# A change to a kernel

A Trainium2 kernel in raw Bass. Each change is traced through the code before it is run; then its result is given, and at the end why.

## The inputs

From the reference program:

~~~python
kernel_name = 'mk_adj_resnorm_d2_adj_r2_83e2f4'
~~~

The reference program's inputs, by name, type and shape:

~~~text
x: float32 [16, 512, 384]
adj: float32 [16, 512, 512]
L0_gnn_wq: float32 [384, 384]
L0_gnn_bq: float32 [384]
L0_gnn_wk: float32 [384, 384]
L0_gnn_bk: float32 [384]
L0_gnn_wv: float32 [384, 384]
L0_gnn_bv: float32 [384]
L0_gnn_wo: float32 [384, 384]
L0_gnn_bo: float32 [384]
L0_gnn_w1: float32 [384, 1536]
L0_gnn_b1: float32 [1536]
L0_gnn_w2: float32 [1536, 384]
L0_gnn_b2: float32 [384]
L0_gnn_alpha1: float32 [384]
L0_gnn_gamma1: float32 [384]
L0_gnn_alpha2: float32 [384]
L0_gnn_gamma2: float32 [384]
L1_gnn_Wq: float32 [384, 384]
L1_gnn_Wk: float32 [384, 384]
L1_gnn_Wv: float32 [384, 384]
L1_gnn_bv: float32 [384]
L1_gnn_Wo: float32 [384, 384]
L1_gnn_bo: float32 [384]
~~~

## The kernel

This version passes the check below. Parts that the changes do not touch are left out, as marked.

~~~python
from contextlib import ExitStack
import concourse.bass as bass
from concourse import mybir
P = 128
ALU = mybir.AluOpType
ACT = mybir.ActivationFunctionType
AX = mybir.AxisListType
F32 = mybir.dt.float32
F32R = mybir.dt.float32r
RMS_EPS = 1e-6
LN_EPS = 1e-5
class Layer:
    def __init__(self, name, heads, dim, passes, adj_factor, rms, guard):
        self.name, self.H, self.dh, self.passes = name, heads, dim, passes
        self.adj_factor, self.rms, self.guard = adj_factor, rms, guard
        D = heads * dim
        self.rows = 2 * dim if passes == 2 else 4 * dim
        self.lo_at = 64 if dim > 32 else 32
        self.per_tile = 2 if dim > 32 else 4
        self.row_step = P // self.per_tile
        self.NT = heads // self.per_tile
        self.v_halves_added = passes == 2
        self.wo_pieces = [(h // self.per_tile, (h % self.per_tile) * self.row_step, dim, h * dim) for h in range(heads)]
        self.tile_dims = P // heads if passes == 2 else dim
        self.tile_heads = P // self.tile_dims
# ... lines 26 to 28 left out
        else:
            self.q_to = [(0, 0, 0), (0, 0, dim), (1, 0, 2 * dim), (1, 0, 3 * dim)]
            self.k_to = [(0, 1, 0), (1, 1, dim), (0, 1, 2 * dim), (1, 1, 3 * dim)]
        self.stacks = 1 + len({s for _, s, _ in self.k_to})
    def ctx_rows(self, head):
        row = (head % self.per_tile) * self.row_step
        return row, row + self.dh
def attention_layer(nc, L, x, adj, w, ident_d, out):
    B, N, D = x.shape
    H, dh, NT, M3, QT = L.H, L.dh, L.NT, D // P, N // P
# ... lines 39 to 52 stand in the diff
    with ExitStack() as ctx:
        def sb(name, shape, dt=F32):
            return ctx.enter_context(nc.sbuf_tensor(f"{L.name}_{name}", shape, dt))
        def sem(name):
            return ctx.enter_context(nc.semaphore(f"{L.name}_{name}"))
        wq_h, wk_h, wv_h = (sb(n, [P, M3, D], F32R) for n in ("wq_h", "wk_h", "wv_h"))
# ... lines 59 to 73 stand in the diff
            k_sum, head_mask = sb("k_sum", [P, M3]), sb("head_mask", [P, L.tile_heads])
# ... lines 75 to 87 stand in the diff
        spread, rstd = sb("spread", [P, QT]), sb("rstd", [P, QT])
        ring = ctx.enter_context(nc.psum_tensor(f"{L.name}_ring", [P, RING, N], F32))
        pt_ps = ctx.enter_context(nc.psum_tensor(f"{L.name}_pt_ps", [P, 2, QT, HALF * P], F32))
        pv_ps = ctx.enter_context(nc.psum_tensor(f"{L.name}_pv_ps", [P, N], F32))
        const_in, consts_set, w_hi, w_lo, bias_set = (sem(n) for n in ("const_in", "consts_set", "w_hi", "w_lo", "bias_set"))
        norm_begun, sum_begun = sem("norm_begun"), sem("sum_begun")
        x_loaded, adj_loaded, x_kept = sem("x_loaded"), sem("adj_loaded"), sem("x_kept")
        bank_full = sem("bank_full")
        xt_hi, xt_lo = sem("xt_hi"), sem("xt_lo")
        qk_hi, qk_lo = sem("qk_hi"), sem("qk_lo")
        q_copied, k_copied = sem("q_copied"), sem("k_copied")
        v_sum, v_hi, v_lo = sem("v_sum"), sem("v_hi"), sem("v_lo")
        k_summed, k_sum_hi, k_sum_split, score_sums, adj_summed, sums_tested = (
            sem(n) for n in ("k_summed", "k_sum_hi", "k_sum_split", "score_sums", "adj_summed", "sums_tested"))
        s_ready, p_exp, keep_ready, inv_ready, p_norm = (sem(n) for n in ("s_ready", "p_exp", "keep_ready", "inv_ready", "p_norm"))
        pt_full, pt_hi, pt_lo = sem("pt_full"), sem("pt_hi"), sem("pt_lo")
        pv_full, ctx_part, ctx_done = sem("pv_full"), sem("ctx_part"), sem("ctx_done")
        ctx_hi, ctx_lo_done = sem("ctx_hi"), sem("ctx_lo_done")
        y_bias, y_res, y_stat, spread_made, rstd_ready, y_scaled, y_ready, y_stored = (
            sem(n) for n in ("y_bias", "y_res", "y_stat", "spread_made", "rstd_ready", "y_scaled", "y_ready", "y_stored"))
        block = ctx.enter_context(nc.Block())
# ... lines 109 to 115 stand in the diff
        n_const = 3 + len(L.wo_pieces) + 3 + (4 if L.rms else 0) + (1 if L.guard else 0)
        halves = [("wq", wq_h, wq_l), ("wk", wk_h, wk_l), ("wv", wv_h, wv_l), ("wo", wo_h, wo_l)]
        x_t = x.rearrange("b (t p) d -> b p t d", p=P)
# ... lines 119 to 121 left out
        def _(sp):
            sp.wait_ge(consts_set, 1)
            for name in ("wq", "wk", "wv"):
# ... lines 125 to 131 stand in the diff
                sp.dma_start(head_mask[:], w["head_mask"]).then_inc(const_in, 16)
            if L.rms:
                sp.dma_start(bq[:], w["bq"]).then_inc(const_in, 16)
                sp.dma_start(bk[:], w["bk"]).then_inc(const_in, 16)
                sp.dma_start(al_row[:], w["alpha"]).then_inc(const_in, 16)
                sp.dma_start(ga_row[:], w["gamma"]).then_inc(const_in, 16)
# ... lines 138 to 144 stand in the diff
                        if L.tile_heads == H:
                            heads, d = slice(0, H), m * L.tile_dims
                        else:
                            heads, d = slice(m * L.tile_heads, (m + 1) * L.tile_heads), 0
                        for half, s, top in to:
# ... lines 150 to 168 stand in the diff
            batch(B - 1, False, True)
            sp.wait_ge(y_ready, B * QT)
            sp.dma_start(out_t[B - 1], y[:]).then_inc(y_stored, 16)
# ... lines 172 to 184 stand in the diff
            def batch(i, first):
                if not first:
                    pow_of(i - 1)
                for h in range(H):
                    for u in range(2):
                        pool.wait_ge(inv_ready, i * (2 * H) + (2 * h + u + 1))
                        if L.guard:
                            pool.wait_ge(keep_ready, i * (2 * H) + (2 * h + u + 1))
                        pool.sem_inc(norm_begun, 1)
                        for t in (2 * u, 2 * u + 1):
                            place = probs[:, (QT * h + t) % PR]
                            pool.tensor_scalar(out=place, in0=place,
                                               scalar1=row_inv[:, h % 2, t:t + 1],
                                               scalar2=row_keep[:, h % 2, t:t + 1] if L.guard else 1.0,
                                               op0=ALU.mult, op1=ALU.mult).then_inc(p_norm, 1)
                    if h == H // 2:
                        pool.wait_ge(x_kept, i * 16 + 16)
                        for t in range(QT):
                            pool.tensor_tensor(out=y[:, t], in0=y[:, t], in1=bo_row[:], op=ALU.add).then_inc(y_bias, 1)
# ... lines 204 to 206 left out
            pow_of(B - 1)
        def split_by_act(act):
            act.wait_ge(const_in, 16 * n_const)
            for name, hi, lo in halves:
                act.activation(hi[:], raw[name], ACT.Copy, scale=q_scale if name == "wq" else 1.0).then_inc(w_hi, 1)
        @block.scalar
        def _(act):
            split_by_act(act)
# ... lines 215 to 243 stand in the diff
                    if k >= PR:
                        act.wait_ge(pt_full, i * (2 * H) + ((k - PR) // 2 + 1))
                    act.activation(probs[:, k % PR], neg_s[:, k % NR], ACT.Exp, scale=-1.0,
                                   bias=neg_max[:, h % 2, t:t + 1],
                                   accum_out=row_sum[:, h % 2, t:t + 1]).then_inc(p_exp, 1)
                def pt_half(h, u):
                    act.wait_ge(pt_full, i * (2 * H) + (2 * h + u + 1))
                    if h:
                        act.wait_ge(pv_full, i * (2 * H) + (2 * h + u - 1))
# ... lines 253 to 260 stand in the diff
                    if 1 <= s <= H:
                        pt_half(s - 1, 0)
                    if s < H:
# ... lines 264 to 286 stand in the diff
                dve.wait_ge(w_hi, k + 1)
                dve.scalar_tensor_tensor(out=lo[:], in0=raw[name], scalar=q_scale if name == "wq" else 1.0,
# ... lines 289 to 294 stand in the diff
                    dve.tensor_scalar(out=spread[:], in0=mean_var[:, :, 1], scalar1=1.0 / D, scalar2=RMS_EPS,
                                      op0=ALU.mult, op1=ALU.add).then_inc(spread_made, 1)
                    dve.wait_ge(rstd_ready, i + 1)
                    for t in range(QT):
                        dve.scalar_tensor_tensor(out=y[:, t], in0=y[:, t], scalar=rstd[:, t:t + 1], in1=al_row[:],
                                                 op0=ALU.mult, op1=ALU.mult).then_inc(y_scaled, 1)
                    for t in range(QT):
                        dve.wait_ge(y_scaled, i * QT + (t + 1))
                        dve.tensor_tensor(out=y[:, t], in0=y[:, t], in1=ga_row[:], op=ALU.add).then_inc(y_ready, 1)
                else:
                    for t in range(QT):
                        dve.wait_ge(y_res, i * QT + (QT + t + 1))
                        dve.bn_stats(stat[:, t], y[:, t]).then_inc(y_stat, 1)
                    for t in range(QT):
                        dve.wait_ge(y_stat, i * QT + (t + 1))
                        dve.sem_inc(sum_begun, 1)
                        dve.bn_aggr(mean_var[:, t], stat[:, t]).then_inc(y_scaled, 1)
                    dve.wait_ge(y_scaled, i * QT + QT)
                    dve.tensor_scalar(out=spread[:], in0=mean_var[:, :, 1], scalar1=LN_EPS, scalar2=None,
                                      op0=ALU.add).then_inc(spread_made, 1)
                    dve.wait_ge(rstd_ready, i + 1)
# ... lines 316 to 350 stand in the diff
                    if t:
# ... lines 352 to 370 stand in the diff
                        dve.wait_ge(p_exp, i * (QT * H) + (k - NR + 1))
                    if L.guard and h >= 2:
                        dve.wait_ge(keep_ready, i * (2 * H) + (2 * (h - 2) + t // 2 + 1))
                    dve.sem_inc(sum_begun, 1)
                    dve.tensor_tensor_reduce(out=neg_s[:, k % NR], in0=ring[:, n % RING], in1=adj_sb[:, t],
                                             scale=-L.adj_factor, scalar=3.0e38, op0=ALU.add, op1=ALU.min,
                                             accum_out=neg_max[:, h % 2, t:t + 1]).then_inc(s_ready, 1)
                def inverses(h, u):
                    two = slice(2 * u, 2 * u + 2)
                    dve.wait_ge(p_exp, i * (QT * H) + (QT * h + 2 * u + 2))
                    if L.guard:
                        if h == 0 and u == 0:
                            dve.wait_ge(sums_tested, i * QT + QT)
                        dve.scalar_tensor_tensor(out=row_keep[:, h % 2, two], in0=neg_max[:, h % 2, two], scalar=0.0,
                                                 in1=sum_nonzero[:, two, h], op0=ALU.not_equal,
                                                 op1=ALU.max).then_inc(keep_ready, 1)
                    dve.reciprocal(row_inv[:, h % 2, two], row_sum[:, h % 2, two]).then_inc(inv_ready, 1)
                def pt_half(h, u):
                    cols = slice(u * HALF * P, (u + 1) * HALF * P)
                    dve.wait_ge(pt_hi, i * (2 * H) + (2 * h + u + 1))
                    dve.tensor_tensor(out=pt_l[:, :, cols], in0=pt_ps[:, u], in1=pt_h[:, :, cols],
# ... lines 392 to 402 stand in the diff
                        sum_scores(s + 1, 0)
                    if s + 1 < H:
                        sum_scores(s + 1, 1)
                    if 1 <= s <= H:
                        pt_half(s - 1, 0)
                    if s < H:
                        inverses(s, 0)
# ... lines 410 to 417 stand in the diff
                        pt_half(s - 1, 1)
                    if s + 1 < H:
# ... lines 420 to 505 stand in the diff
                        if not L.v_halves_added:
                            pe.matmul(to, v_hl[:, t, h, dh:2 * dh], pt_h[:, t, cols], start=False, stop=False)
                        last = pe.matmul(to, hi, pt_l[:, t, cols], start=False, stop=(t == QT - 1))
                    last.then_inc(pv_full, 1)
                def transposed(h, u):
# ... lines 511 to 513 left out
                    for c in range(QT):
                        for k in range(HALF):
                            last = pe.transpose(pt_ps[:, u, c, k * P:(k + 1) * P],
# ... lines 517 to 524 left out
                for s in range(H + 2):
# ... lines 526 to 530 left out
                        weigh(s - 2, 1)
                    if s + 1 < H:
# ... lines 533 to 553 stand in the diff
    M3, QT = D // P, N // P
    RING = 4
    LAG = 2
    R = M3 + FT
    with ExitStack() as ctx:
        def sb(name, shape, dt=F32):
            return ctx.enter_context(nc.sbuf_tensor(f"ff_{name}", shape, dt))
        def sem(name):
            return ctx.enter_context(nc.semaphore(f"ff_{name}"))
# ... lines 563 to 569 left out
        at_h, at_l = sb("at_h", [P, M3, N], F32R), sb("at_l", [P, M3, N], F32R)
# ... lines 571 to 575 left out
        ring = ctx.enter_context(nc.psum_tensor("ff_ring", [P, RING, N], F32))
        sums = ctx.enter_context(nc.psum_tensor("ff_sums", [P, QT, N], F32))
        const_in, consts_set, w_hi, w_lo = (sem(n) for n in ("const_in", "consts_set", "w_hi", "w_lo"))
        a_loaded, a_kept, x_loaded, x_gamma = (sem(n) for n in ("a_loaded", "a_kept", "x_loaded", "x_gamma"))
        bank_full, xt_hi, xt_lo, h_lin, h_mul, h_hi, h_lo = (
            sem(n) for n in ("bank_full", "xt_hi", "xt_lo", "h_lin", "h_mul", "h_hi", "h_lo"))
        down_done, sums_full = sem("down_done"), sem("sums_full")
        y_sum, y_res, y_square, y_scaled, y_mixed, y_stat, y_aggr, spread_made, rstd_ready, y_ready, y_stored = (
# ... lines 584 to 595 left out
            def batch(i, first, last):
                if not first:
                    sp.wait_ge(y_res, i * QT)
                sp.wait_ge(a_loaded, i * 16 + 16)
                sp.dma_start(a_res[:], a_in[:]).then_inc(a_kept, 16)
                if not last:
                    sp.wait_ge(bank_full, i * R + M3)
                    sp.wait_ge(a_kept, i * 16 + 16)
                    sp.dma_start(a_in[:], a_t[i + 1]).then_inc(a_loaded, 16)
                if not first:
                    sp.wait_ge(y_mixed, i * QT)
                sp.dma_start(x_res[:], x_t[i]).then_inc(x_loaded, 16)
                if not first:
                    sp.wait_ge(y_ready, i * QT)
                    sp.dma_start(out_t[i - 1], y[:]).then_inc(y_stored, 16)
# ... lines 611 to 652 left out
            def batch(i, first, last):
                for f in range(FT + 1):
                    if f < FT:
                        n = M3 + f
                        act.wait_ge(bank_full, i * R + (n + 1))
                        act.activation(tanh[:, f % 2], ring[:, n % RING], ACT.Tanh, scale=0.5, bias=b1_half[:, f:f + 1])
                        act.activation(lin[:, f % 2], ring[:, n % RING], ACT.Identity,
                                       bias=b1[:, f:f + 1]).then_inc(h_lin, 1)
                    if f:
                        g = f - 1
                        act.wait_ge(h_mul, i * FT + (g + 1))
                        if g >= 3:
                            act.wait_ge(down_done, i * (FT - 1) + (g - 2))
                        elif not first and g < 2:
                            act.wait_ge(down_done, i * (FT - 1) + (g - 1))
                        elif not first:
                            act.wait_ge(sums_full, i * QT)
                        act.activation(hid_h[:, g % 3], act_f[:, g % 2], ACT.Copy).then_inc(h_hi, 1)
                    if f == 3 and not first:
                        squares_of(i - 1)
                if not last:
                    x_transposed(i + 1)
# ... lines 675 to 733 left out
            def batch(i, first, second, last):
                for f in range(FT + 1):
                    if f < FT:
                        dve.wait_ge(h_lin, i * FT + (f + 1))
                        if f >= 2 or not first:
                            dve.wait_ge(h_lo, i * FT + (f - 1))
                        dve.scalar_tensor_tensor(out=act_f[:, f % 2], in0=tanh[:, f % 2], scalar=1.0, in1=lin[:, f % 2],
                                                 op0=ALU.add, op1=ALU.mult).then_inc(h_mul, 1)
                    if f:
                        g = f - 1
                        dve.wait_ge(h_hi, i * FT + (g + 1))
                        dve.tensor_tensor(out=hid_l[:, g % 3], in0=act_f[:, g % 2], in1=hid_h[:, g % 3],
                                          op=ALU.subtract).then_inc(h_lo, 1)
                    if not first and f < FT:
                        finish_part(i - 1, f, second)
                if not last:
                    x_transposed(i + 1)
                if not first:
                    finish_part(i - 1, FT, second)
                for t in range(QT):
                    if not first:
                        dve.wait_ge(y_res, i * QT - (QT - 1) + t)
                    dve.wait_ge(sums_full, i * QT + (t + 1))
                    dve.tensor_tensor(out=total[:, t], in0=sums[:, t, 0:D], in1=b2_row[:], op=ALU.add).then_inc(y_sum, 1)
# ... lines 758 to 817 left out
def build(nc, a, out, B, N, D):
# ... lines 819 to 827 left out
    attention_layer(nc, Layer("a1", 12, 32, 1, 2.0, False, True), x2, a["adj"],
                    dict({k: a[f"L1_gnn_{n}"] for k, n in (("wq", "Wq"), ("wk", "Wk"), ("wv", "Wv"), ("wo", "Wo"),
                                                           ("bv", "bv"), ("bo", "bo"))}, head_mask=a["head_mask"]),
                    a["ident"], out)
# ... lines 832 to 838 stand in the diff
    import numpy as _np
    import concourse.bacc as _bacc
# ... lines 841 to 843 left out
    inputs = dict(inputs, ident=_np.eye(P, dtype=_np.float32),
                  head_mask=_np.tile(_np.eye(4, dtype=_np.float32), (32, 1)))
    arrays, args = {}, {}
    for name, v in inputs.items():
        v = _np.asarray(v)
        if name in ROWS:
            v = _np.broadcast_to(v, (P, v.shape[0]))
        elif name in TRANSPOSED:
            v = v.T
        if name in BY_DIMENSION:
            v = _np.moveaxis(v.reshape(*v.shape[:-1], 8, 3, 16), -3, -1).reshape(v.shape)
        if name in BY_DIMENSION_1:
# ... lines 856 to 861 stand in the diff
    B, N, D = inputs["x"].shape
    out = nc.dram_tensor("out_0_dram", (B, N, D), _mybir.dt.float32, kind="ExternalOutput").ap()
    build(nc, args, out, B, N, D)
    r = _run(nc, [arrays], core_ids=[0])
    return r.results[0]["out_0_dram"]
~~~

## The check

Each version is built for the chip and then run in the instruction-level simulator with its race detector on. The run must end, and the outputs must be finite and agree with the reference within bounds. A version can fail by a data race, a semaphore race, a deadlock, NaN or inf, wrong values, a read of memory that it has not written, or a refusal by the build. The simulator fills memory that was never written with NaN and refuses most reads of bytes that still belong to an earlier tile.

## Change 1, to the kernel above

~~~diff
--- before.py
+++ after.py
@@ -39,14 +39,21 @@
     SCALE = (float(dh) ** -0.5) if L.rms else (float(D) ** -0.5)
     q_scale = SCALE / L.adj_factor
     HALF = QT // 2
-    XT, QK, VV, SS = 0, M3, M3 + 2 * M3, M3 + 2 * M3 + QT
-    OO = SS + QT * H
+    SS, XT = 0, QT * H
+    QK = XT + M3
+    VV = QK + 2 * M3
+    ZZ = VV + QT
+    OO = ZZ + (1 if L.guard else 0)
     R = OO + QT
+    AHEAD = OO - XT
     RING = 3
-    def prior(n):
-        if n >= RING:
-            return n - RING
-        return max(m for m in range(R) if m % RING == n) - R
+    def uses(i, n, last=False):
+        if isinstance(i, int) and i < 0:
+            return QT + (n - XT + 1)
+        return i * R + (R - XT) + n + 1 - (AHEAD if last and n >= XT else 0)
+    def prior(n, last):
+        here = [m for m in range(n) if m % RING == n % RING and not (last and XT <= m < OO)]
+        return here[-1] if here else max(m for m in range(R) if m % RING == n % RING) - R
     n_copies = [16 * len(to) for to in (L.q_to, L.k_to)]
     PR = 6
     NR = 5
@@ -59,15 +66,18 @@
         wq_l, wk_l, wv_l = (sb(n, [P, M3, D], F32R) for n in ("wq_l", "wk_l", "wv_l"))
         wo_h, wo_l = sb("wo_h", [P, NT, D], F32R), sb("wo_l", [P, NT, D], F32R)
         bq, bk = sb("bq", [P, M3]), sb("bk", [P, M3])
-        bv_row, bo_row = sb("bv_row", [P, D]), sb("bo_row", [P, D])
+        bo_row = sb("bo_row", [P, D])
+        bv_row = None if L.rms else sb("bv_row", [P, D])
+        bv_col = sb("bv_col", [dh, H]) if L.rms else None
         al_row, ga_row = (sb("al_row", [P, D]), sb("ga_row", [P, D])) if L.rms else (None, None)
         ident = sb("ident", [P, P])
         minus_half = sb("minus_half", [P, QT])
         adj_sb = sb("adj", [P, QT, N])
         x_in = sb("x_in", [P, QT, D])
-        at_h, at_l = sb("at_h", [P, 4, N], F32R), sb("at_l", [P, 4, N], F32R)
-        ctx_f = sb("ctx_f", [P, 4, N])
-        q_places = 2 if L.guard else 1
+        at_h, at_l = sb("at_h", [P, M3, N], F32R), sb("at_l", [P, M3, N], F32R)
+        ct_h, ct_l = sb("ct_h", [P, NT, N], F32R), sb("ct_l", [P, NT, N], F32R)
+        ctx_f = sb("ctx_f", [P, 2, N])
+        q_places = 3 if L.guard else 1
         q_half = sb("q_half", [P, q_places, 2, N], F32R)
         k_half = sb("k_half", [P, 2, N], F32R)
         if L.guard:
@@ -75,13 +85,12 @@
             k_sum_h, k_sum_l = (sb(n, [P, M3, L.tile_heads], F32R) for n in ("k_sum_h", "k_sum_l"))
             adj_sum, sum_nonzero = sb("adj_sum", [P, QT]), sb("sum_nonzero", [P, QT, H])
         stack = sb("stack", [P, L.stacks, H, N], F32R)
-        v_f = sb("v_f", [P, 2, D])
-        v_hl = sb("v_hl", [P, QT, H, 2 * L.lo_at], F32R)
+        v_f = None if L.rms else sb("v_f", [P, 2, D])
+        v_hl = sb("v_hl", [P, QT, H, L.lo_at + dh], F32R)
         probs = sb("probs", [P, PR, N])
         neg_s = sb("neg_s", [P, NR, N])
         neg_max, row_sum, row_inv, row_keep = (sb(n, [P, 2, QT]) for n in ("neg_max", "row_sum", "row_inv", "row_keep"))
         pt_h, pt_l = sb("pt_h", [P, QT, N], F32R), sb("pt_l", [P, QT, N], F32R)
-        ctx_lo = sb("ctx_lo", [dh, N])
         y = sb("y", [P, QT, D])
         stat = sb("stat", [P, QT, 6])
         mean_var = sb("mean_var", [P, QT, 2])
@@ -109,7 +118,7 @@
         def staged(ap, tiles):
             return ap.rearrange("p a b -> p (a b)")[:, 0:tiles * D].rearrange("p (a b) -> p a b", a=tiles)
         raw = {"wq": staged(probs[:, 0:3], M3), "wk": staged(probs[:, 3:6], M3), "wv": staged(y[:], M3),
-               "wo": staged(ctx_f[:], NT)}
+               "wo": staged(neg_s[:], NT)}
         by_head = lambda ap: ap.rearrange("p (h d) -> p h d", h=H)
         v_his = [v_hl[:, t, :, 0:dh] for t in range(QT)]
         v_los = [v_hl[:, t, :, L.lo_at:L.lo_at + dh] for t in range(QT)]
@@ -125,7 +134,7 @@
                 sp.dma_start(raw[name], w[name].rearrange("(t p) n -> p t n", p=P)).then_inc(const_in, 16)
             for tile, row, n, r0 in L.wo_pieces:
                 sp.dma_start(raw["wo"][row:row + n, tile, :], w["wo"][r0:r0 + n, :]).then_inc(const_in, 16)
-            sp.dma_start(bv_row[:], w["bv"]).then_inc(const_in, 16)
+            sp.dma_start(bv_col[:] if L.rms else bv_row[:], w["bv"]).then_inc(const_in, 16)
             sp.dma_start(bo_row[:], w["bo"]).then_inc(const_in, 16)
             sp.dma_start(ident[:], ident_d).then_inc(const_in, 16)
             if L.guard:
@@ -138,7 +147,7 @@
             sp.dma_start(x_in[:], x_t[0]).then_inc(x_loaded, 16)
             sp.dma_start(adj_sb[:], adj_t[0]).then_inc(adj_loaded, 16)
             sp.wait_ge(w_lo, len(halves))
-            def batch(i, first, last):
+            def to_stacks(i):
                 for m in range(M3):
                     for which, (to, done) in enumerate(((L.q_to, q_copied), (L.k_to, k_copied))):
                         sp.wait_ge(qk_lo, i * (2 * M3) + (2 * m + which + 1))
@@ -150,19 +159,19 @@
                             sp.dma_start(stack[top + d:top + d + L.tile_dims, s, heads, :].bitcast(F32),
                                          (k_half[:, half] if which else q_half[:, m % q_places, half]).bitcast(F32)
                                          ).then_inc(done, 16)
+            def batch(i, first, last):
                 if not first:
                     sp.wait_ge(y_ready, i * QT)
                     sp.dma_start(out_t[i - 1], y[:]).then_inc(y_stored, 16)
-                sp.wait_ge(x_loaded, i * 16 + 16)
-                if not first:
                     sp.wait_ge(y_stored, i * 16)
                 sp.dma_start(y[:], x_in[:]).then_inc(x_kept, 16)
                 if not last:
-                    sp.wait_ge(bank_full, i * R + M3)
                     sp.wait_ge(x_kept, i * 16 + 16)
                     sp.dma_start(x_in[:], x_t[i + 1]).then_inc(x_loaded, 16)
                     sp.wait_ge(s_ready, i * (QT * H) + QT * H)
                     sp.dma_start(adj_sb[:], adj_t[i + 1]).then_inc(adj_loaded, 16)
+                    to_stacks(i + 1)
+            to_stacks(0)
             batch(0, True, False)
             with sp.Fori(1, B - 1) as i:
                 batch(i, False, False)
@@ -172,13 +181,14 @@
             sp.wait_ge(y_stored, B * 16)
         @block.gpsimd
         def _(pool):
+            pool.memset(neg_s[:], 0.0).then_inc(consts_set, 1)
             pool.memset(ctx_f[:], 0.0).then_inc(consts_set, 1)
             pool.memset(v_hl[:].bitcast(F32), 0.0).then_inc(consts_set, 1)
             pool.memset(minus_half[:], -0.5).then_inc(consts_set, 1)
             if not L.rms:
                 pool.memset(bq[:], 0.0).then_inc(consts_set, 1)
                 pool.memset(bk[:], 0.0).then_inc(consts_set, 1)
-            pool.wait_ge(consts_set, 3 if L.rms else 5)
+            pool.wait_ge(consts_set, 4 if L.rms else 6)
             def pow_of(i):
                 pool.wait_ge(spread_made, i + 1)
                 pool.tensor_tensor(out=rstd[:], in0=spread[:], in1=minus_half[:], op=ALU.pow).then_inc(rstd_ready, 1)
@@ -215,29 +225,33 @@
             if L.rms:
                 act.activation(bq[:], bq[:], ACT.Copy, scale=q_scale).then_inc(bias_set, 1)
                 act.wait_ge(bias_set, 1)
-            with act.Fori(0, B) as i:
+            def x_tiles(i):
                 for d in range(M3):
-                    act.wait_ge(bank_full, i * R + (XT + d + 1))
+                    act.wait_ge(bank_full, uses(i - 1, XT + d))
                     act.activation(at_h[:, d], ring[:, (XT + d) % RING], ACT.Copy).then_inc(xt_hi, 1)
-                for m in range(M3):
-                    for which, (bias, to, done) in enumerate(((bq, L.q_to, q_copied), (bk, L.k_to, k_copied))):
-                        n = QK + 2 * m + which
-                        act.wait_ge(bank_full, i * R + (n + 1))
-                        places = 1 if which else q_places
-                        if m >= places:
-                            act.wait_ge(done, i * (M3 * n_copies[which]) + (m - places + 1) * n_copies[which])
-                        if L.guard and not which and m >= places:
-                            act.wait_ge(score_sums, i * M3 + (m - places + 1))
-                        act.activation(k_half[:, 0] if which else q_half[:, m % q_places, 0], ring[:, n % RING], ACT.Identity,
-                                       bias=bias[:, m:m + 1]).then_inc(qk_hi, 1)
+            def qk_tiles(i, m):
+                for which, (bias, to, done) in enumerate(((bq, L.q_to, q_copied), (bk, L.k_to, k_copied))):
+                    n = QK + 2 * m + which
+                    act.wait_ge(bank_full, uses(i - 1, n))
+                    places = 1 if which else q_places
+                    if m >= places:
+                        act.wait_ge(done, i * (M3 * n_copies[which]) + (m - places + 1) * n_copies[which])
+                    act.activation(k_half[:, 0] if which else q_half[:, m % q_places, 0], ring[:, n % RING],
+                                   ACT.Identity, bias=bias[:, m:m + 1]).then_inc(qk_hi, 1)
+            def v_tiles(i):
                 for t in range(QT):
-                    act.wait_ge(v_sum, i * QT + (t + 1))
-                    act.activation(v_his[t], by_head(v_f[:, t % 2]), ACT.Copy).then_inc(v_hi, 1)
+                    if L.rms:
+                        act.wait_ge(bank_full, uses(i - 1, VV + t))
+                        act.activation(v_his[t], by_head(ring[:, (VV + t) % RING, 0:D]), ACT.Copy).then_inc(v_hi, 1)
+                    else:
+                        act.wait_ge(v_sum, i * QT + (t + 1))
+                        act.activation(v_his[t], by_head(v_f[:, t % 2]), ACT.Copy).then_inc(v_hi, 1)
                 if L.guard:
                     act.wait_ge(adj_loaded, i * 16 + 16)
                     for t in range(QT):
                         act.activation(probs[:, t], adj_sb[:, t], ACT.Copy,
                                        accum_out=adj_sum[:, t:t + 1]).then_inc(adj_summed, 1)
+            def batch(i, last):
                 def exp_of(h, t):
                     k = QT * h + t
                     act.wait_ge(s_ready, i * (QT * H) + (k + 1))
@@ -253,8 +267,10 @@
                     act.activation(pt_h[:, :, u * HALF * P:(u + 1) * HALF * P], pt_ps[:, u], ACT.Copy).then_inc(pt_hi, 1)
                 def ctx_tile(c):
                     act.wait_ge(ctx_done, i * H + (c + 1) * L.per_tile)
-                    act.activation(at_h[:, c], ctx_f[:, c], ACT.Copy).then_inc(ctx_hi, 1)
+                    act.activation(ct_h[:, c], ctx_f[:, c % 2], ACT.Copy).then_inc(ctx_hi, 1)
                 for s in range(H + 2):
+                    if s == H - 1 and not last:
+                        x_tiles(i + 1)
                     if s < H:
                         exp_of(s, 0)
                         exp_of(s, 1)
@@ -264,23 +280,36 @@
                         exp_of(s, 2)
                     if s >= 2:
                         act.wait_ge(pv_full, i * (2 * H) + 2 * (s - 1))
-                        if L.v_halves_added:
-                            act.activation(ctx_lo[:], pv_ps[L.lo_at:L.lo_at + dh], ACT.Copy).then_inc(ctx_part, 1)
-                        else:
-                            act.activation(ctx_f[slice(*L.ctx_rows(s - 2)), (s - 2) // L.per_tile], pv_ps[0:dh],
-                                           ACT.Copy).then_inc(ctx_done, 1)
+                        c, in_tile = divmod(s - 2, L.per_tile)
+                        if in_tile == 0 and c != 1:
+                            act.wait_ge(ctx_lo_done, i * NT + (NT + max(c - 1, 0)))
+                        part = L.lo_at if L.v_halves_added else 0
+                        act.activation(ctx_f[slice(*L.ctx_rows(s - 2)), c % 2], pv_ps[part:part + dh],
+                                       ACT.Copy).then_inc(ctx_part if L.v_halves_added else ctx_done, 1)
                     if 1 <= s <= H:
                         pt_half(s - 1, 1)
                     if s < H:
                         exp_of(s, 3)
                     if s >= 3 and (s - 2) % L.per_tile == 0:
                         ctx_tile((s - 2) // L.per_tile - 1)
+                    if s >= H - 1 and not last:
+                        qk_tiles(i + 1, s - (H - 1))
                 ctx_tile(NT - 1)
+                if not last:
+                    v_tiles(i + 1)
                 if L.rms:
                     for t in range(QT):
                         act.wait_ge(y_res, i * QT + (QT + t + 1))
                         act.activation(probs[:, t, 0:D], y[:, t], ACT.Square,
                                        accum_out=mean_var[:, t, 1:2]).then_inc(y_stat, 1)
+                    act.wait_ge(y_stat, i * QT + QT)
+            x_tiles(0)
+            for m in range(M3):
+                qk_tiles(0, m)
+            v_tiles(0)
+            with act.Fori(0, B - 1) as i:
+                batch(i, False)
+            batch(B - 1, True)
         @block.vector
         def _(dve):
             for k, (name, hi, lo) in enumerate(halves):
@@ -289,6 +318,7 @@
                                          in1=hi[:], op0=ALU.mult, op1=ALU.subtract).then_inc(w_lo, 1)
             dve.wait_ge(w_lo, 4)
             dve.sem_inc(y_res, QT)
+            dve.sem_inc(ctx_lo_done, NT)
             def finish(i):
                 if L.rms:
                     dve.wait_ge(y_stat, i * QT + QT)
@@ -316,35 +346,42 @@
                     for t in range(QT):
                         dve.tensor_scalar(out=y[:, t], in0=y[:, t], scalar1=mean_var[:, t, 0:1],
                                           scalar2=rstd[:, t:t + 1], op0=ALU.subtract, op1=ALU.mult).then_inc(y_ready, 1)
-            def batch(i, first):
+            def x_tiles(i):
                 for d in range(M3):
                     dve.wait_ge(xt_hi, i * M3 + (d + 1))
                     dve.tensor_tensor(out=at_l[:, d], in0=ring[:, (XT + d) % RING], in1=at_h[:, d],
                                       op=ALU.subtract).then_inc(xt_lo, 1)
-                for m in range(M3):
-                    for which, (bias, to, done) in enumerate(((bq, L.q_to, q_copied), (bk, L.k_to, k_copied))):
-                        n = QK + 2 * m + which
-                        dve.wait_ge(qk_hi, i * (2 * M3) + (2 * m + which + 1))
-                        if L.guard and which:
-                            dve.tensor_reduce(out=k_sum[:, m:m + 1], in_=ring[:, n % RING], axis=AX.X,
-                                              op=ALU.add).then_inc(k_summed, 1)
-                        half = k_half if which else q_half[:, m % q_places]
-                        dve.scalar_tensor_tensor(out=half[:, 1], in0=ring[:, n % RING],
-                                                 scalar=bias[:, m:m + 1], in1=half[:, 0],
-                                                 op0=ALU.add, op1=ALU.subtract).then_inc(qk_lo, 1)
-                        if L.guard and which:
-                            dve.wait_ge(k_summed, i * M3 + (m + 1))
-                            dve.tensor_scalar(out=k_sum_h[:, m], in0=head_mask[:], scalar1=k_sum[:, m:m + 1],
-                                              scalar2=None, op0=ALU.mult).then_inc(k_sum_hi, 1)
-                            dve.wait_ge(k_sum_hi, i * M3 + (m + 1))
-                            dve.scalar_tensor_tensor(out=k_sum_l[:, m], in0=head_mask[:], scalar=k_sum[:, m:m + 1],
-                                                     in1=k_sum_h[:, m], op0=ALU.mult,
-                                                     op1=ALU.subtract).then_inc(k_sum_split, 1)
+            def qk_tiles(i, m):
+                for which, bias in enumerate((bq, bk)):
+                    n = QK + 2 * m + which
+                    dve.wait_ge(qk_hi, i * (2 * M3) + (2 * m + which + 1))
+                    if L.guard and which:
+                        dve.tensor_reduce(out=k_sum[:, m:m + 1], in_=ring[:, n % RING], axis=AX.X,
+                                          op=ALU.add).then_inc(k_summed, 1)
+                    half = k_half if which else q_half[:, m % q_places]
+                    dve.scalar_tensor_tensor(out=half[:, 1], in0=ring[:, n % RING],
+                                             scalar=bias[:, m:m + 1], in1=half[:, 0],
+                                             op0=ALU.add, op1=ALU.subtract).then_inc(qk_lo, 1)
+                    if L.guard and which:
+                        dve.wait_ge(k_summed, i * M3 + (m + 1))
+                        dve.tensor_scalar(out=k_sum_h[:, m], in0=head_mask[:], scalar1=k_sum[:, m:m + 1],
+                                          scalar2=None, op0=ALU.mult).then_inc(k_sum_hi, 1)
+                        dve.wait_ge(k_sum_hi, i * M3 + (m + 1))
+                        dve.scalar_tensor_tensor(out=k_sum_l[:, m], in0=head_mask[:], scalar=k_sum[:, m:m + 1],
+                                                 in1=k_sum_h[:, m], op0=ALU.mult,
+                                                 op1=ALU.subtract).then_inc(k_sum_split, 1)
+            def v_tiles(i, first):
+                if L.rms:
+                    for t in range(QT):
+                        dve.wait_ge(v_hi, i * QT + (t + 1))
+                        dve.tensor_tensor(out=v_los[t], in0=by_head(ring[:, (VV + t) % RING, 0:D]),
+                                          in1=v_his[t], op=ALU.subtract).then_inc(v_lo, 1)
+                    return
                 for t in range(QT + 1):
                     if t < QT:
                         n = VV + t
-                        dve.wait_ge(bank_full, i * R + (n + 1))
-                        if t >= 2:
+                        dve.wait_ge(bank_full, uses(i - 1, n))
+                        if t >= 2 or not first:
                             dve.wait_ge(v_lo, i * QT + (t - 1))
                         dve.tensor_tensor(out=v_f[:, t % 2], in0=ring[:, n % RING, 0:D], in1=bv_row[:],
                                           op=ALU.add).then_inc(v_sum, 1)
@@ -352,19 +389,19 @@
                         dve.wait_ge(v_hi, i * QT + t)
                         dve.tensor_tensor(out=v_los[t - 1], in0=by_head(v_f[:, (t - 1) % 2]),
                                           in1=v_his[t - 1], op=ALU.subtract).then_inc(v_lo, 1)
-                if L.guard:
-                    dve.wait_ge(score_sums, i * M3 + M3)
-                    for t in range(QT):
-                        dve.wait_ge(adj_summed, i * QT + (t + 1))
-                        dve.tensor_scalar(out=sum_nonzero[:, t], in0=pv_ps[:, t * H:(t + 1) * H],
-                                          scalar1=adj_sum[:, t:t + 1], scalar2=0.0, op0=ALU.add,
-                                          op1=ALU.not_equal).then_inc(sums_tested, 1)
+                dve.wait_ge(bank_full, uses(i - 1, ZZ))
                 if not first:
-                    finish(i - 1)
+                    dve.wait_ge(keep_ready, i * (2 * H))
+                for t in range(QT):
+                    dve.wait_ge(adj_summed, i * QT + (t + 1))
+                    dve.tensor_scalar(out=sum_nonzero[:, t], in0=ring[:, ZZ % RING, t * H:(t + 1) * H],
+                                      scalar1=adj_sum[:, t:t + 1], scalar2=0.0, op0=ALU.add,
+                                      op1=ALU.not_equal).then_inc(sums_tested, 1)
+            def batch(i, first, last):
                 def sum_scores(h, t):
                     k = QT * h + t
                     n = SS + k
-                    dve.wait_ge(bank_full, i * R + (n + 1))
+                    dve.wait_ge(bank_full, uses(i, n))
                     if k == 0:
                         dve.wait_ge(adj_loaded, i * 16 + 16)
                     if k >= NR:
@@ -392,11 +429,15 @@
                                       op=ALU.subtract).then_inc(pt_lo, 1)
                 def ctx_tile(c):
                     dve.wait_ge(ctx_hi, i * NT + (c + 1))
-                    dve.tensor_tensor(out=at_l[:, c], in0=ctx_f[:, c], in1=at_h[:, c],
+                    dve.tensor_tensor(out=ct_l[:, c], in0=ctx_f[:, c % 2], in1=ct_h[:, c],
                                       op=ALU.subtract).then_inc(ctx_lo_done, 1)
                 for t in range(QT):
                     sum_scores(0, t)
+                if not first:
+                    finish(i - 1)
                 for s in range(H + 2):
+                    if s == H - 1 and not last:
+                        x_tiles(i + 1)
                     if 1 <= s <= H:
                         inverses(s - 1, 1)
                     if s + 1 < H:
@@ -410,8 +451,9 @@
                     if s >= 2 and L.v_halves_added:
                         g = s - 2
                         dve.wait_ge(ctx_part, i * H + (g + 1))
-                        dve.tensor_tensor(out=ctx_f[slice(*L.ctx_rows(g)), g // L.per_tile], in0=pv_ps[0:dh],
-                                          in1=ctx_lo[:], op=ALU.add).then_inc(ctx_done, 1)
+                        rows = ctx_f[slice(*L.ctx_rows(g)), g // L.per_tile % 2]
+                        dve.scalar_tensor_tensor(out=rows, in0=pv_ps[0:dh], scalar=bv_col[:, g:g + 1], in1=rows,
+                                                 op0=ALU.add, op1=ALU.add).then_inc(ctx_done, 1)
                     if s + 1 < H:
                         sum_scores(s + 1, 2)
                     if 1 <= s <= H:
@@ -420,86 +462,95 @@
                         sum_scores(s + 1, 3)
                     if s >= 3 and (s - 2) % L.per_tile == 0:
                         ctx_tile((s - 2) // L.per_tile - 1)
+                    if s >= H - 1 and not last:
+                        qk_tiles(i + 1, s - (H - 1))
                 ctx_tile(NT - 1)
+                if not last:
+                    v_tiles(i + 1, False)
                 dve.wait_ge(y_bias, i * QT + QT)
                 for t in range(QT):
                     n = OO + t
-                    dve.wait_ge(bank_full, i * R + (n + 1))
+                    dve.wait_ge(bank_full, uses(i, n, last))
                     dve.tensor_tensor(out=y[:, t], in0=ring[:, n % RING, 0:D], in1=y[:, t],
                                       op=ALU.add).then_inc(y_res, 1)
-            batch(0, True)
-            with dve.Fori(1, B) as i:
-                batch(i, False)
+            x_tiles(0)
+            for m in range(M3):
+                qk_tiles(0, m)
+            v_tiles(0, True)
+            batch(0, True, False)
+            with dve.Fori(1, B - 1) as i:
+                batch(i, False, False)
+            batch(B - 1, False, True)
             finish(B - 1)
         @block.tensor
         def _(pe):
             pe.wait_ge(w_lo, 4)
-            pe.wait_ge(consts_set, 3 if L.rms else 5)
-            with pe.Fori(0, B) as i:
-                def claim(n):
-                    m = prior(n)
-                    if m < 0:
-                        pe.wait_ge(y_res, i * QT + (m + R - OO + 1))
-                    else:
-                        start, done, each = [u for u in ((XT, xt_lo, M3), (QK, qk_lo, 2 * M3), (VV, v_sum, QT),
-                                                         (SS, s_ready, QT * H), (OO, y_res, QT)) if u[0] <= m][-1]
-                        pe.wait_ge(done, i * each + (m - start + 1 + (QT if done is y_res else 0)))
+            pe.wait_ge(consts_set, 4 if L.rms else 6)
+            stages = ((SS, s_ready, QT * H, 0), (XT, xt_lo, M3, 1), (QK, qk_lo, 2 * M3, 1),
+                      (VV, v_lo if L.rms else v_sum, QT, 1), (ZZ, sums_tested, QT, 1), (OO, y_res, QT, 1))
+            def claim(i, n, before=False, last=False):
+                m = prior(n, last)
+                if before and m < XT:
                     return ring[:, n % RING]
+                turn, m = (i, m) if m >= 0 else (i - 1, m + R)
+                start, done, each, ahead = [u for u in stages if u[0] <= m][-1]
+                if done is sums_tested:
+                    m = start + QT - 1
+                pe.wait_ge(done, turn * each + (ahead * each + m - start + 1))
+                return ring[:, n % RING]
+            def x_tiles(i, before=False):
                 pe.wait_ge(x_loaded, i * 16 + 16)
                 for d in range(M3):
-                    bank = claim(XT + d)
+                    bank = claim(i - 1, XT + d, before)
                     for t in range(QT):
                         last = pe.transpose(bank[:, t * P:(t + 1) * P], x_in[:, t, d * P:(d + 1) * P], ident[:])
                     last.then_inc(bank_full, 1)
-                def sum_of_scores(m):
-                    pe.wait_ge(k_sum_split, i * M3 + (m + 1))
-                    for t in range(QT):
-                        at = t * H + m * L.tile_heads
-                        to, toks = pv_ps[:, at:at + L.tile_heads], slice(t * P, (t + 1) * P)
-                        for k, (half, sums) in enumerate(((0, k_sum_h), (0, k_sum_l), (1, k_sum_h), (1, k_sum_l))):
-                            last = pe.matmul(to, q_half[:, m % q_places, half, toks], sums[:, m],
-                                             start=(k == 0), stop=(k == 3))
-                    last.then_inc(score_sums, 1)
-                for m in range(M3):
-                    for which, (w_h_, w_l_) in enumerate(((wq_h, wq_l), (wk_h, wk_l))):
-                        n = QK + 2 * m + which
-                        bank = claim(n)
-                        for d in range(M3):
-                            if m == 0 and which == 0:
-                                pe.wait_ge(xt_lo, i * M3 + (d + 1))
-                            cols = slice(m * P, (m + 1) * P)
-                            pe.matmul(bank, w_h_[:, d, cols], at_h[:, d], start=(d == 0), stop=False)
-                            pe.matmul(bank, w_h_[:, d, cols], at_l[:, d], start=False, stop=False)
-                            last = pe.matmul(bank, w_l_[:, d, cols], at_h[:, d], start=False, stop=(d == M3 - 1))
-                        last.then_inc(bank_full, 1)
-                    if L.guard and m:
-                        sum_of_scores(m - 1)
+            def qk_tiles(i, m, before=False):
+                for which, (w_h_, w_l_) in enumerate(((wq_h, wq_l), (wk_h, wk_l))):
+                    bank = claim(i - 1, QK + 2 * m + which, before)
+                    for d in range(M3):
+                        if m == 0 and which == 0:
+                            pe.wait_ge(xt_lo, i * M3 + (d + 1))
+                        cols = slice(m * P, (m + 1) * P)
+                        pe.matmul(bank, w_h_[:, d, cols], at_h[:, d], start=(d == 0), stop=False)
+                        pe.matmul(bank, w_h_[:, d, cols], at_l[:, d], start=False, stop=False)
+                        last = pe.matmul(bank, w_l_[:, d, cols], at_h[:, d], start=False, stop=(d == M3 - 1))
+                    last.then_inc(bank_full, 1)
+            def v_tiles(i, before=False):
                 for t in range(QT):
-                    bank = claim(VV + t)[:, 0:D]
+                    bank = claim(i - 1, VV + t, before)[:, 0:D]
                     toks = slice(t * P, (t + 1) * P)
                     for d in range(M3):
                         pe.matmul(bank, at_h[:, d, toks], wv_h[:, d], start=(d == 0), stop=False)
                         pe.matmul(bank, at_h[:, d, toks], wv_l[:, d], start=False, stop=False)
                         last = pe.matmul(bank, at_l[:, d, toks], wv_h[:, d], start=False, stop=(d == M3 - 1))
                     last.then_inc(bank_full, 1)
-                    if L.guard and t == 0:
-                        sum_of_scores(M3 - 1)
+                if L.guard:
+                    bank = claim(i - 1, ZZ, before)
+                    pe.wait_ge(k_sum_split, i * M3 + M3)
+                    for m in range(M3):
+                        for t in range(QT):
+                            at = t * H + m * L.tile_heads
+                            to, toks = bank[:, at:at + L.tile_heads], slice(t * P, (t + 1) * P)
+                            for k, (half, sums) in enumerate(((0, k_sum_h), (0, k_sum_l), (1, k_sum_h), (1, k_sum_l))):
+                                last = pe.matmul(to, q_half[:, m % q_places, half, toks], sums[:, m],
+                                                 start=(k == 0), stop=(k == 3))
+                    last.then_inc(bank_full, 1)
+            def batch(i, last_batch):
                 def score(h, t):
-                    bank = claim(SS + QT * h + t)
+                    bank = claim(i, SS + QT * h + t)
                     for s in range(1, L.stacks):
                         last = pe.matmul(bank, stack[0:L.rows, 0, h, t * P:(t + 1) * P],
                                          stack[0:L.rows, s, h, :], start=(s == 1), stop=(s == L.stacks - 1))
                     last.then_inc(bank_full, 1)
                 def weigh(h, u):
                     pe.wait_ge(pt_lo, i * (2 * H) + (2 * h + u + 1))
-                    if L.guard and h == 0 and u == 0:
-                        pe.wait_ge(sums_tested, i * QT + QT)
                     if h and u == 0:
                         pe.wait_ge(ctx_done, i * H + h)
                     cols = slice(u * HALF * P, (u + 1) * HALF * P)
                     for t in range(QT):
                         if L.v_halves_added:
-                            to, hi = pv_ps[0:2 * L.lo_at, cols], v_hl[:, t, h, :]
+                            to, hi = pv_ps[0:L.lo_at + dh, cols], v_hl[:, t, h, :]
                         else:
                             to, hi = pv_ps[0:dh, cols], v_hl[:, t, h, 0:dh]
                         pe.matmul(to, hi, pt_h[:, t, cols], start=(t == 0), stop=False)
@@ -533,21 +584,38 @@
                         score(s + 1, 2)
                     if 1 <= s <= H:
                         transposed(s - 1, 1)
+                    if s >= H - 1 and not last_batch:
+                        qk_tiles(i + 1, s - (H - 1))
                     if s + 1 < H:
                         score(s + 1, 3)
                     if 1 <= s <= H:
                         weigh(s - 1, 0)
                     if s + 2 < H:
                         score(s + 2, 0)
-                pe.wait_ge(ctx_lo_done, i * NT + NT)
+                    if s == H - 2 and not last_batch:
+                        x_tiles(i + 1)
+                if not last_batch:
+                    v_tiles(i + 1)
+                pe.wait_ge(ctx_lo_done, i * NT + 2 * NT)
                 for t in range(QT):
-                    bank = claim(OO + t)[:, 0:D]
+                    bank = claim(i, OO + t, last=last_batch)[:, 0:D]
                     toks = slice(t * P, (t + 1) * P)
                     for c in range(NT):
-                        pe.matmul(bank, at_h[:, c, toks], wo_h[:, c], start=(c == 0), stop=False)
-                        pe.matmul(bank, at_h[:, c, toks], wo_l[:, c], start=False, stop=False)
-                        last = pe.matmul(bank, at_l[:, c, toks], wo_h[:, c], start=False, stop=(c == NT - 1))
+                        pe.matmul(bank, ct_h[:, c, toks], wo_h[:, c], start=(c == 0), stop=False)
+                        pe.matmul(bank, ct_h[:, c, toks], wo_l[:, c], start=False, stop=False)
+                        last = pe.matmul(bank, ct_l[:, c, toks], wo_h[:, c], start=False, stop=(c == NT - 1))
                     last.then_inc(bank_full, 1)
+            pe.sem_inc(bank_full, QT)
+            x_tiles(0, True)
+            for m in range(M3):
+                qk_tiles(0, m, True)
+            v_tiles(0, True)
+            pe.wait_ge(v_lo, QT)
+            if L.guard:
+                pe.wait_ge(sums_tested, QT)
+            with pe.Fori(0, B - 1) as i:
+                batch(i, False)
+            batch(B - 1, True)
 def feed_forward_layer(nc, a, x, w, ident_d, out):
     B, N, D = a.shape
     FT = w["w1"].shape[1] // P
@@ -832,7 +900,7 @@
 COLUMNS = ("L0_gnn_bq", "L0_gnn_bk", "L0_gnn_b1")
 BY_DIMENSION = ("L0_gnn_wq", "L0_gnn_bq", "L0_gnn_wk", "L0_gnn_bk")
 BY_DIMENSION_1 = ("L1_gnn_Wq", "L1_gnn_Wk")
-ROWS = ("L0_gnn_bv", "L0_gnn_bo", "L0_gnn_b2", "L0_gnn_alpha1", "L0_gnn_gamma1", "L0_gnn_alpha2",
+ROWS = ("L0_gnn_bo", "L0_gnn_b2", "L0_gnn_alpha1", "L0_gnn_gamma1", "L0_gnn_alpha2",
         "L0_gnn_gamma2", "L1_gnn_bv", "L1_gnn_bo")
 TRANSPOSED = ("L1_gnn_Wq", "L1_gnn_Wk", "L1_gnn_Wv", "L1_gnn_Wo")
 def kernel(**inputs):
@@ -856,6 +924,8 @@
             v = v.reshape(-1, 3, 4, 32).swapaxes(-2, -1).reshape(v.shape)
         if name in COLUMNS:
             v = v.reshape(-1, P).T
+        if name == "L0_gnn_bv":
+            v = v.reshape(8, -1).T
         v = _np.ascontiguousarray(v)
         arrays[f"in_{name}_dram"] = v
         args[name] = nc.dram_tensor(f"in_{name}_dram", v.shape, _mybir.dt.from_np(v.dtype), kind="ExternalInput").ap()
~~~

### Trace

1. The diff in order.
- Numbering: scores come first, then `XT`, `QK`, `VV`, new `ZZ`, `OO`. `uses` is new and `prior` is rewritten.
- Buffers: `bv_col` replaces `bv_row` in the rms layer; `at_*` is sized `M3`; `ct_h`/`ct_l` are new; `ctx_f` has 2 places; `q_half` has 3 with the guard; `v_hl` shrinks; `ctx_lo` goes.
- `wo` is staged in `neg_s`; the bv DMA target changes.
- SP: `to_stacks(i + 1)` runs ahead; the `x_loaded` and `bank_full` waits go.
- Pool: one more memset, so `consts_set` reaches 4 or 6.
- ACT: tile functions run one batch ahead; pv low rows are copied into `ctx_f`, with waits on `ctx_lo_done`.
- DVE: `ctx_lo_done` is seeded; the same reordering; the context sum becomes `scalar_tensor_tensor` with `bv_col`.
- PE: `claim` takes a turn; key-sum scores move from `pv_ps` to bank `ZZ`; there is a prologue; the last batch is separate.
- Host: bv is reshaped to `(8, -1).T`.

2. Sizes. D = 384 and M3 = 3 (12 heads of 32; the other layer's host reshape uses 8). Taking N = 512 makes one ring place a 2 KiB bank: ring 3 + pt_ps 4 + pv_ps 1 = 8 banks. For 8 heads of 48 (rms): per_tile 2, row_step 64, lo_at 64, NT 4, XT 32, QK 35, VV 41, OO 45, R 49, AHEAD 13. For 12 heads: XT 48, QK 51, VV 57, ZZ 61, OO 62, R 66, AHEAD 14.

3. Do the `bank_full` counts hold? `pe.sem_inc(bank_full, QT)` gives 4, and the rms prologue adds 13, giving 17. Score 0 of batch 0: `uses(0, 0)` = 17 + 1 = 18, correct. Next-batch x tile 0: `uses(0, 32)` = 17 + 32 + 1 = 50; PE has 17 + 32 = 49 before it, correct. OO: 17 + 45 + 1 = 63; PE has 49 + 13 = 62 before it, correct. Score 0 of batch 1: 49 + 18 = 67, after 66. A last batch skips 13 and its formula subtracts 13. The prologue branch gives 4 + 1 for XT. The counts agree.

4. Can a ring bank be overwritten too early? `prior(0)` is 48 - 49 = -1, so `y_res` is awaited at i*4 + 4, with seed 4. At i = 0 the seed alone meets this, but `pe.wait_ge(v_lo, QT)` and the guard's `sums_tested` wait free the prologue banks. Middle: XT = 32 has prior 29, awaiting `s_ready` i*32 + 30. QK = 35 has prior 32, awaiting `xt_lo` (i+1)*3 + 1. In the last batch 45, 46, 47 have priors 30, 31, 29 and 48 has 45. Guard: OO+2 = 64 has prior 61, awaiting all four `sums_tested`. Closed.

5. Does dropping SP's waits expose `x_in`? Batch i's reload follows `to_stacks(i)`, whose `qk_lo` waits cover all six projections. Those follow the transposes, which followed `x_loaded`. Reload is therefore ordered behind PE reads, and `x_kept` orders the copy into y.

6. `adj_sb` and `sum_nonzero`: the next adj load waits for all `s_ready`; ACT's adj copies precede these through `adj_summed` on DVE. Writing the next `sum_nonzero` waits for `keep_ready` (i+1)*24, all of batch i's reads. `probs` is reused for the adj copies only after `ctx_tile(NT - 1)`, behind every pv product and hence every transpose.

7. `ctx_f` with two places: tile c = 0 awaits i*NT + NT (seed 4, or all of the previous batch), c = 1 rests on that, c = 2 awaits NT + 1, c = 3 NT + 2. Each covers the subtraction that last read its place. `ctx_tile(0)` is issued at s = 4 in the rms layer and place 0 returns at s = 6, so no cycle. Padding rows 48-63 and 112-127 are zeroed in both places, and PE's `consts_set` wait covers the memset.

8. Staging `wo`: `neg_s` holds 5*512 = 2560 elements, wo needs 4*384 = 1536. The neg_s memset is the first `consts_set` increment and SP awaits 1, so pad rows are zero before the pieces land. Memsets total 4 and 6, matching both waits.

9. Space. `k_to` of the guard layer names only s = 1, so two stacks: 49152 bytes. Weights 36864; rows, biases and constants 3624; adj 8192; x_in 6144; at 12288; ct 12288; ctx_f 4096; q 12288; k 4096; guard items 332; stack 49152; v_f 3072; v_hl 12288; probs 12288; neg_s 10240; row statistics 128; pt 16384; y 6144; remaining 160. The sum is 210068, under the limit of about 208 KiB. The rms layer, even granted three stacks, sums to about 209256. Space closes.

10. Is the bias arithmetic sound? Normalised probabilities sum to 1 in the rms layer, so adding bv per head to the context equals adding it to v. `v.reshape(8, -1).T` is [48, 8], matching `bv_col` [dh, H]; column g is head g.

11. Is the new DVE operand set legal? `dve.scalar_tensor_tensor(out=rows, in0=pv_ps[0:dh], scalar=bv_col[:, g:g + 1], in1=rows, ...)`. One input, `pv_ps`, is in PSUM, within the one-PSUM-tensor limit. The other two are SBUF. For g = 0, `ctx_rows` gives (0, 48): `rows` starts at partition 0 and `bv_col` at 0. For g = 1, row = 1 * 64, so `rows` is partitions 64:112 while `bv_col[:, 1:2]` still starts at 0. The same holds for g = 3, 5, 7.

12. Does anything permit that difference? The Trainium skill, "VectorE: DVE Perf Modes", says the back end compares start partitions of the SBUF inputs of `scalar_tensor_tensor`, pointer scalar included, and refuses with NCC_IBIR297 when they differ. Its exemption is for a pointer scalar in PSUM; `bv_col` comes from `sb`. The removed instruction had `in1=ctx_lo[:]` at partition 0 as its only SBUF input and only its output at 64, so it never met the comparison. The branch is taken because `v_halves_added` is `passes == 2`, the layer carrying `bv_col`. The finding stands on 64 against 0.

13. Other new operands: ACT's copy from `pv_ps[64:112]` to rows 0 or 64 has one input. `rows` is read and written in place behind `ctx_part`, and the next head's pv product awaits `ctx_done`.

14. Forecast. Counts, bank claims, reuse and space close. What remains is the odd-head context sum, independent of schedule and met before simulation: an SBUF pointer scalar at partition 0 beside an SBUF tensor at 64. The build is expected to refuse it.

Verdict before the run: the build refuses it (chance of passing: 10 in 100).

### Result

The version passed the check.

## Why change 1 passed

A near version failed with a data race:

~~~text
PsumBankConflict: PSUM bank conflict (core 0): PE WRITE(a0_ring) and the earlier Activation READ(a0_ring) both use PSUM bank 0, partitions 0-31, and nothing orders them: the earlier instruction is Activation instruction #16 and engine PE is only synchronized with Activation instructions through #15.
Prior Instruction I-437 : ACT Activation wait:S[a0_bank_full]>=15 out=[dt.float32r@a0_v_hl_set+896:[[3584, 128], [112, 8], [1, 48]]] in=[dt.float32@a0_ring_set:[[1536, 128], [1, 384]], 0, 1, 0] func=ActivationFunctionType.Copy  update:S[a0_v_hi]++1
[cut]
~~~

From that version to this one:

~~~diff
--- before.py
+++ after.py
@@ -303,4 +303,5 @@
                         act.activation(probs[:, t, 0:D], y[:, t], ACT.Square,
                                        accum_out=mean_var[:, t, 1:2]).then_inc(y_stat, 1)
+                    act.wait_ge(y_stat, i * QT + QT)
             x_tiles(0)
             for m in range(M3):
@@ -610,4 +611,7 @@
                 qk_tiles(0, m, True)
             v_tiles(0, True)
+            pe.wait_ge(v_lo, QT)
+            if L.guard:
+                pe.wait_ge(sums_tested, QT)
             with pe.Fori(0, B - 1) as i:
                 batch(i, False)
~~~

The tightest place is PE's first score after the prologue, in the layer whose R is 49. Score 0 takes ring bank 0. `prior(0)` is 48 - 49 = -1, so `claim` waits for `y_res` at 4 when i is 0. DVE's `sem_inc(y_res, QT)` already meets that, although no output tile has used the bank. The bank's real last user is v tile 1: n = 42, and 42 % 3 = 0.

The near version's message names that ACT read. Its wait is `a0_bank_full` >= 15, which is 4 + (42 - 32 + 1), and it writes `v_hl` at offset 896, which is t = 1. PE's last relevant wait was the claim of tile 44, prior 41, at `v_lo` 1. That covers only v tile 0, which fits "only synchronized ... through #15". The PE write is score 0, the next tile after v tile 1 to use ring bank 0.

`pe.wait_ge(v_lo, QT)` closes it. Each `v_lo` increment follows `v_hi`, so both readers are done with every v bank. `sums_tested` does the same for bank `ZZ` in the guard layer. In later batches the output tiles do come between, so the `y_res` waits are true ones. The deciding rule, that two engines on one bank need an order, is in the message and in the Trainium skill's PSUM page.

On a chip. No chip run of this version is shown, and a pass in the simulator leaves that open.

The trace in hindsight. Steps 11 and 12 led to the wrong forecast. The partitions were read correctly: `rows` starts at 64 for odd heads and `bv_col[:, g:g + 1]` at 0. Step 12 took the Trainium skill's NCC_IBIR297 refusal as a rule of this check. The check's build accepted the instruction; whether that build applies the back end's NCC_IBIR297 test is not shown.

By the page's hang model, this instruction has only one SBUF tensor input, since `pv_ps` is in PSUM and `bv_col` is a pointer scalar. It is therefore not an A; for odd heads its scalar and `rows` start in different quadrants, which by the model holds the next Vector instruction. That part of the page was not weighed.

No printed line of the passing kernel shows whether the build accepts or refuses such a pair, so the forecast rested on the page alone and merited less certainty. Step 4 named the two prologue waits and was right. No step visited the added `act.wait_ge(y_stat, i * QT + QT)`, which orders the `Square` writes to `probs` before the next batch's `exp_of` writes. The message does not concern it.

To carry over. When a loop's first stages move into a prologue and a semaphore is seeded for a bank's supposed last user, find the bank's actual last reader before the first trip and the wait that covers it. Weigh a compiler refusal quoted by a page separately from what the check's own build enforces.
